# A change to a kernel

A Trainium2 kernel in raw Bass. Each change is traced through the code before it is run; then its result is given, and at the end why.

## The inputs

The reference program's inputs, by name, type and shape:

~~~text
x: float32 [8, 128, 512]
ctx_1024: float32 [8, 2048, 512]
L0_xattn_Wq: float32 [512, 16, 64]
L0_xattn_bq: float32 [16, 64]
L0_xattn_Wk: float32 [512, 16, 64]
L0_xattn_bk: float32 [16, 64]
L0_xattn_Wv: float32 [512, 16, 64]
L0_xattn_bv: float32 [16, 64]
L0_xattn_Wo: float32 [16, 64, 512]
L0_xattn_bo: float32 [512]
L0_attn_Wq: float32 [512, 512]
L0_attn_bq: float32 [512]
L0_attn_Wk: float32 [512, 512]
L0_attn_bk: float32 [512]
L0_attn_Wv: float32 [512, 512]
L0_attn_bv: float32 [512]
L0_attn_Wo: float32 [512, 512]
L0_attn_bo: float32 [512]
L0_ffn_wg: float32 [512, 8]
L0_ffn_W1: float32 [8, 512, 2048]
L0_ffn_b1: float32 [8, 2048]
L0_ffn_W2: float32 [8, 2048, 512]
L0_ffn_b2: float32 [8, 512]
~~~

## The kernel

This version passes the check below. Parts that the changes do not touch are left out, as marked.

~~~python
import concourse.bass as bass
from concourse import mybir
from contextlib import ExitStack
F32 = mybir.dt.float32
F32R = mybir.dt.float32r
I32 = mybir.dt.int32
U32 = mybir.dt.uint32
ALU = mybir.AluOpType
ACT = mybir.ActivationFunctionType
AX = mybir.AxisListType
P = 128
B = 8
D = 512
DT = D // P
TOK = B * P
S = 2048
ST = S // P
XH, DK = 16, 64
XG = 4
NCH = S // 512
EPS = 1e-5
# ... lines 22 to 24 left out
def cross_attention(nc, ctx, wk_split, wv_split, q_split, bk, ident, o_parts, row_scale, used, batches=B):
# ... lines 26 to 30 left out
    def fill_no(m, last=False):
# ... lines 32 to 35 left out
    with es:
        sb = lambda n, s, d: es.enter_context(nc.sbuf_tensor(n, s, d))
        ps = lambda n, s, d: es.enter_context(nc.psum_tensor(n, s, d))
        sem = lambda n: new_semaphore(nc, n, used)
# ... lines 40 to 42 left out
        wk = sb("wk_pairs", [P, 2, 2, DT, P], F32R)
        wv = sb("wv_group", [P, 2, DT, 256], F32R)
# ... lines 45 to 53 left out
        scale = sb("scale", [P, XH], F32)
# ... lines 55 to 82 left out
        def q_load(sp, b, g, i):
            for u in range(2):
                sp.dma_start(q[64 * u:64 * u + 64, i, :, :].bitcast(F32),
                             q_split[bass.ds((4 * g + i) * DK, DK), b, :, :]).then_inc(q_in[i], 16)
        def wv_load(sp, g):
            for n in range(2):
                sp.dma_start(wv[:, n, :, :].bitcast(F32), wv_split[n, :, :, 256 * g:256 * g + 256]).then_inc(wv_in, 16)
        def wk_load(sp, g, p):
            c = 256 * g + 128 * p
            for n in range(2):
                sp.dma_start(wk[:, p, n, :, :].bitcast(F32), wk_split[n, :, :, c:c + P]).then_inc(wk_in[p], 16)
# ... lines 94 to 96 left out
        def _(sp):
            def batch(b, last):
# ... lines 99 to 124 left out
                with nc.allow_non_contiguous_dma(reason="one number per token and head"):
                    sp.dma_start(row_scale[b, :, :], scale[:, :]).then_inc(scale_out, 16)
# ... lines 127 to 155 left out
        def _(pe):
# ... lines 157 to 200 left out
            def transpose(b, h, j):
                pe.wait_ge(exped, 64 * b + 4 * h + j + 1)
                if h or j:
                    pe.wait_ge(pt_lo, 64 * b + 4 * h + j)
                for k in range(4):
                    last = nc.tensor.transpose(pT[:, k, :], probs[:, P * (4 * j + k):P * (4 * j + k) + P], ident[:, :])
                last.then_inc(transposed, 1)
# ... lines 208 to 220 left out
            def batch(b, last):
# ... lines 222 to 245 left out
                weigh(b, XH - 1, 3)
            for u in range(ST):
# ... lines 248 to 250 left out
                else:
                    pe.wait_ge(ctx_in[u], 16)
                    for t in range(DT):
                        last = nc.tensor.transpose(pJ[:, u, P * t:P * t + P], stage[:, u, P * t:P * t + P], ident[:, :])
# ... lines 255 to 265 left out
        def _(act):
            def fill_hi_ctx(no, bk_, u):
                act.wait_ge(filled, no + 1)
                nc.scalar.copy(ctx_hi[:, :, P * u:P * u + P],
                               pJ[:, bk_, :].rearrange("p (t s) -> p t s", t=DT)).then_inc(fill_hi, 1)
            def fill_hi_vk(no, bk_, g, i, j):
                act.wait_ge(filled, no + 1)
                if i < 2:
                    n = 2 * (4 * i + j)
                    nc.scalar.copy(values[:, g % 2, n:n + 2, :, 0:DK],
                                   pJ[:, bk_, :].rearrange("p (s h k) -> p s h k", s=2, h=4)).then_inc(fill_hi, 1)
                    return
                for a in range(2):
                    x = 2 * (i - 2) + a
                    last = nc.scalar.activation(keys[0:DK, x, 512 * j:512 * j + 512], pJ[DK * a:DK * a + DK, bk_, :],
                                                ACT.Identity, bias=bk_sb[:, 4 * g + x:4 * g + x + 1])
                last.then_inc(fill_hi, 1)
            def exp(b, h, c):
# ... lines 284 to 286 left out
                nc.scalar.activation(probs[:, 512 * c:512 * c + 512], pS[:, 512 * c:512 * c + 512], ACT.Exp,
                                     bias=neg_max[:, h % 2:h % 2 + 1],
                                     accum_out=sums[:, h % XH, c:c + 1]).then_inc(exped, 1)
            def copy_o(b, h):
                act.wait_ge(weighed, 64 * b + 4 * h + 4)
                act.wait_ge(o_added, 16 * b + h + 1)
                nc.scalar.copy(o_copy[:, :], pO[:, 0:2 * P]).then_inc(o_copied, 1)
            def batch(b, last):
                for g in range(XG):
                    more = not (last and g == XG - 1)
                    for i in range(4):
                        h = 4 * g + i
                        for j in range(4):
# ... lines 300 to 307 left out
                            nc.scalar.copy(probsT[:, j % 2, :, 0, :], pT[:, :, :]).then_inc(pt_hi, 1)
# ... lines 309 to 321 left out
                copy_o(b, XH - 1)
# ... lines 323 to 335 left out
        def _(dve):
            def fill_lo_ctx(no, bk_, u):
                dve.wait_ge(fill_hi, no + 1)
                nc.vector.tensor_tensor(ctx_lo[:, :, P * u:P * u + P],
                                        pJ[:, bk_, :].rearrange("p (t s) -> p t s", t=DT),
                                        ctx_hi[:, :, P * u:P * u + P].bitcast(F32), ALU.subtract).then_inc(fill_lo, 1)
            def fill_lo_vk(no, bk_, g, i, j):
                dve.wait_ge(fill_hi, no + 1)
                if i < 2:
                    n = 2 * (4 * i + j)
                    nc.vector.tensor_tensor(values[:, g % 2, n:n + 2, :, DK:2 * DK],
                                            pJ[:, bk_, :].rearrange("p (s h k) -> p s h k", s=2, h=4),
                                            values[:, g % 2, n:n + 2, :, 0:DK].bitcast(F32),
                                            ALU.subtract).then_inc(fill_lo, 1)
                    return
                for a in range(2):
                    x = 2 * (i - 2) + a
                    last = nc.vector.scalar_tensor_tensor(
                        out=keys[DK:P, x, 512 * j:512 * j + 512], in0=pJ[DK * a:DK * a + DK, bk_, :],
                        scalar=bk_sb[:, 4 * g + x:4 * g + x + 1],
                        in1=keys[0:DK, x, 512 * j:512 * j + 512].bitcast(F32), op0=ALU.add, op1=ALU.subtract)
# ... lines 357 to 366 left out
            def row_sum(b, h):
# ... lines 368 to 370 left out
                if h == 0:
                    dve.wait_ge(scale_out, 16 * b + 16)
                nc.vector.reciprocal(scale[:, h:h + 1], total[:, h:h + 1]).then_inc(scaled, 1)
            def batch(b, last):
                for g in range(XG):
                    more = not (last and g == XG - 1)
                    for i in range(4):
                        h = 4 * g + i
                        for j in range(4):
                            m = 16 * g + 4 * i + j
                            k = m - FIRST_CTX
                            turn = not last and 0 <= k < ST // 2
                            if turn:
                                fill_lo_ctx(PRO + PER * b + ctx_no(2 * k), ctx_no(2 * k) % 2, 2 * k)
                            dve.wait_ge(pt_hi, 64 * b + 4 * h + j + 1)
                            nc.vector.tensor_tensor(probsT[:, j % 2, :, 1, :], pT[:, :, :],
                                                    probsT[:, j % 2, :, 0, :].bitcast(F32),
                                                    ALU.subtract).then_inc(pt_lo, 1)
                            if turn:
                                fill_lo_ctx(PRO + PER * b + ctx_no(2 * k + 1), ctx_no(2 * k + 1) % 2, 2 * k + 1)
                            if j == 0 and h:
                                add_o(b, h - 1)
                            if j == 0:
                                row_sum(b, h)
                            if j == 1 and (more or i < 3):
                                maxima(b, h + 1)
                            if more:
                                fill_lo_vk(PRO + PER * b + fill_no(m, last), fill_no(m) % 2, (g + 1) % XG, i, j)
                add_o(b, XH - 1)
            dve.sem_inc(o_added, 1)
            dve.sem_inc(o_out[0], 16)
            dve.sem_inc(o_out[1], 16)
            dve.sem_inc(scale_out, 16)
            dve.wait_ge(bias_in, 16)
            for u in range(ST):
                fill_lo_ctx(u, u % 2, u)
            for m in range(16):
                fill_lo_vk(ST + m, m % 2, 0, m // 4, m % 4)
            maxima(0, 0)
            if batches > 1:
                with dve.Fori(0, batches - 1) as b:
                    batch(b, False)
            batch(batches - 1, True)
def chain(eng, done):
    count = [0]
    def step(ins):
        count[0] += 1
        ins.then_inc(done, 1)
        eng.wait_ge(done, count[0])
    return step
def norm_steps(nc, dve, step, x, stats, mv, t):
    step(nc.vector.bn_stats(stats[:, t, :], x[:, t, :]))
    step(nc.vector.bn_aggr(mv[:, t, :], stats[:, t, :]))
def prepare(nc, x, wq, bq, wk, wv, ident, wk_split, wv_split, q_split, used):
    es = ExitStack()
    with es:
# ... lines 427 to 438 stand in the diff
        mv = sb("p_mv", [P, B, 2], F32)
        veps = sb("p_veps", [P, B], F32)
        std = sb("p_std", [P, B], F32)
        rstd = sb("p_rstd", [P, B], F32)
        q32 = sb("p_q32", [P, 2, 512], F32)
# ... lines 444 to 450 stand in the diff
        made = sem("p_made")
        step_done = sem("p_step")
# ... lines 453 to 459 stand in the diff
        q_hi, q_parts = sem("p_qhi"), sem("p_qparts")
        w_hi, w_lo = sem("p_whi"), sem("p_wlo")
# ... lines 462 to 481 stand in the diff
            sp.wait_ge(w_out, 64)
            for n in range(2):
                sp.wait_ge(q_out[n], 16 * 8)
        @block.gpsimd
        def _(pool):
            nc.gpsimd.memset(ident[:, :], 0.0).then_inc(made, 1)
# ... lines 488 to 511 stand in the diff
                    dve.wait_ge(q_out[n % 2], 16 * (n // 2))
                q4 = q32[:, n % 2, :].rearrange("p (b t) -> p b t", b=4)
                nc.vector.tensor_copy(qb[:, n % 2, :, 0, :], q4).then_inc(q_hi, 1)
                dve.wait_ge(q_hi, n + 1)
                nc.vector.tensor_tensor(qb[:, n % 2, :, 1, :], q4, qb[:, n % 2, :, 0, :].bitcast(F32),
# ... lines 517 to 560 stand in the diff
def self_attention(nc, x, xo, x_bv, x_bo, o_parts, row_scale, wq, bq, wk, bk, wv, bv, wo, bo, ident, x1, used):
    es = ExitStack()
    with es:
        sb = lambda n, s, d, e=es: e.enter_context(nc.sbuf_tensor(n, s, d))
        ps = lambda n, s, d, e=es: e.enter_context(nc.psum_tensor(n, s, d))
        sem = lambda n: new_semaphore(nc, n, used)
        BF16 = mybir.dt.bfloat16
        v_sb = sb("s_v", [P, B, D], F32)
        AT = sb("s_AT", [P, NM, P], F32)
        s_ = sb("s_rowsum", [P, NM], F32)
        ls = sb("s_ls", [P, NM], F32)
        NQ = NM // 4
        def four(n):
            return slice(4 * n, 4 * n + 4)
        def over(t, n):
            return t[:, four(n)].unsqueeze(2).to_broadcast([P, 4, P])
        half = ExitStack()
        w_p = sb("s_wp", [P, 3, 2, DT, D], F32R, half)
        q_sb = sb("s_q", [P, DT, TOK], F32, half)
        k_sb = sb("s_k", [P, DT, TOK], F32, half)
        bqk = sb("s_bqk", [P, 2, DT], F32, half)
        bq8 = sb("s_bq8", [P, DT], F32, half)
        bvb = sb("s_bv", [P, D], F32, half)
        mv = sb("s_mv", [P, B, 2], F32, half)
        rstd = sb("s_rstd", [P, B], F32, half)
        with half:
            with ExitStack() as s1:
                xo_sb = sb("a_xo", [P, XH // 2, D], F32, s1)
                ua = sb("a_ua", [P, 2, 2, XH // 2, P], F32, s1)
                us = sb("a_us", [P, XH // 2, P], F32, s1)
                oT = sb("a_oT", [P, 2, XH // 2, P], F32, s1)
                rs = sb("a_rs", [P, B, XH], F32, s1)
                rsx = sb("a_rsx", [P, XH // 2, P], F32, s1)
                xbo = sb("a_xbo", [P, D], F32, s1)
                xbv = sb("a_xbv", [P, XH // 2], F32, s1)
                w_raw = sb("a_w", [P, DT, D], F32, s1)
                stats = sb("a_stats", [P, B, 6], F32, s1)
                veps = sb("a_veps", [P, B], F32, s1)
                std = sb("a_std", [P, B], F32, s1)
                pR = ps("a_pR", [P, 2, 2, 4, P], F32, s1)
                pY = ps("a_pY", [P, 2, D], F32, s1)
                pB = ps("a_pB", [P, D], F32, s1)
                xs_in, xo_in, rs_in, c_in = (sem(n) for n in ("a_xs_in", "a_xo_in", "a_rs_in", "a_c_in"))
                w_in, w_hi, w_lo = sem("a_w_in"), sem("a_w_hi"), sem("a_w_lo")
                u_in = [sem("a_u_in0"), sem("a_u_in1")]
                widened, spread, added, merged = sem("a_widened"), sem("a_spread"), sem("a_added"), sem("a_merged")
                bias_made, bias_ready = sem("a_bias_made"), sem("a_bias_ready")
                projected, xb_done = sem("a_projected"), sem("a_xb")
                step_done, var_ready, std_ready = sem("a_step"), sem("a_var"), sem("a_std")
                x1_done = sem("a_x1")
                block = s1.enter_context(nc.Block())
                @block.sync
                def _(sp):
                    def u_load(b):
                        for n in range(2):
                            for u in range(2):
                                sp.dma_start(ua[DK * u:DK * u + DK, b % 2, n, :, :],
                                             o_parts[b].rearrange("(a u) k t -> u k a t", u=2)[u, DK * n:DK * n + DK, :, :]
# ... lines 619 to 626 left out
                    for out, src in ((xbo, x_bo), (bvb, bv)):
                        sp.dma_start(out[:, :], src.rearrange("(a d) -> a d", a=1).to_broadcast([P, D])).then_inc(c_in, 16)
                    u_load(1)
                    sp.dma_start(x1[:, :, :], x.rearrange("b p d -> p b d")).then_inc(xs_in, 16)
                    for b in range(2, B):
                        sp.wait_ge(added, b - 1)
                        u_load(b)
                        if b % 2 == 0:
                            n = b // 2 - 1
                            if n:
                                sp.wait_ge(w_lo, n)
                            sp.dma_start(w_raw[:, :, :], (wq, wk, wv)[n].rearrange("(t p) d -> p t d", p=P)).then_inc(w_in, 16)
                    sp.wait_ge(w_in, 48)
                @block.tensor
                def _(pe):
                    def spread_scales(b):
# ... lines 643 to 645 left out
                        for a in range(XH // 2):
                            last = nc.tensor.transpose(pR[:, b % 2, a // 4, a % 4, :], rsx[:, a, :], ident[:, :])
# ... lines 648 to 650 left out
                    for a in range(XH // 2):
                        last = nc.tensor.matmul(pB[:, :], xbv[:, a:a + 1].to_broadcast([P, P]), xo_sb[:, a, :],
                                                start=a == 0, stop=a == XH // 2 - 1)
                    last.then_inc(bias_made, 1)
                    for b in range(B):
# ... lines 656 to 660 left out
                        for a in range(XH // 2):
                            last = nc.tensor.matmul(pY[:, b % 2, :], oT[:, b % 2, a, :], xo_sb[:, a, :],
                                                    start=a == 0, stop=a == XH // 2 - 1)
                        last.then_inc(projected, 1)
                @block.gpsimd
                def _(pool):
                    for b in range(B):
# ... lines 668 to 672 left out
                        if b == 0:
                            pool.wait_ge(bias_ready, 1)
                            pool.wait_ge(xs_in, 16)
                        nc.gpsimd.tensor_tensor(x1[:, b, :], x1[:, b, :], xbo[:, :], ALU.add).then_inc(xb_done, 1)
                        if b in (3, 5, 7):
                            n = b // 2 - 1
                            pool.wait_ge(w_hi, n + 1)
                            nc.gpsimd.tensor_tensor(w_p[:, n, 1, :, :], w_raw[:, :, :], w_p[:, n, 0, :, :].bitcast(F32),
                                                    ALU.subtract).then_inc(w_lo, 1)
                @block.vector
                def _(dve):
                    step = chain(dve, step_done)
                    def residual(b):
# ... lines 686 to 689 left out
                        norm_steps(nc, dve, step, x1, stats, mv, b)
                    for b in range(B):
# ... lines 692 to 695 left out
                        nc.vector.tensor_tensor(oT[:, b % 2, :, :], us[:, :, :],
                                                pR[:, b % 2, :, :, :].rearrange("p a b t -> p (a b) t"), ALU.mult).then_inc(merged, 1)
                        if b == 0:
                            dve.wait_ge(c_in, 64)
                            dve.wait_ge(bias_made, 1)
                            nc.vector.tensor_tensor(xbo[:, :], pB[:, :], xbo[:, :], ALU.add).then_inc(bias_ready, 1)
# ... lines 702 to 704 left out
                    nc.vector.tensor_scalar_add(veps[:, :], mv[:, :, 1], EPS).then_inc(var_ready, 1)
                    step(nc.vector.tensor_scalar(bq8[:, :], bqk[:, 0, :], DK ** -0.5, None, ALU.mult))
                    dve.wait_ge(std_ready, 1)
                    step(nc.vector.reciprocal(rstd[:, :], std[:, :]))
                @block.scalar
                def _(act):
                    act.wait_ge(rs_in, 16)
                    for b in range(B):
                        if b:
                            act.wait_ge(spread, b)
                        nc.scalar.copy(rsx[:, :, :].rearrange("p a (u k) -> p (a u) k", u=2),
                                       rs[:, b, :].unsqueeze(2).to_broadcast([P, XH, DK])).then_inc(widened, 1)
                        if b in (3, 5, 7):
                            n = b // 2 - 1
                            act.wait_ge(w_in, 16 * n + 16)
                            nc.scalar.copy(w_p[:, n, 0, :, :], w_raw[:, :, :]).then_inc(w_hi, 1)
                    act.wait_ge(var_ready, 1)
                    nc.scalar.activation(std[:, :], veps[:, :], ACT.Sqrt).then_inc(std_ready, 1)
            with ExitStack() as s2:
                lm = AT
                xn = sb("b_xn", [P, 2, D], F32, s2)
                xT = sb("b_xT", [P, 2, DT, TOK], F32R, s2)
                ex = sb("b_ex", [P, 2, 4, P], F32, s2)
                nm = sb("b_nm", [P, NM], F32, s2)
                pt = ps("b_pt", [P, 2, DT, P], F32, s2)
                pw = ps("b_pw", [P, 2, 512], F32, s2)
                pL = ps("b_pL", [P, 2, 4, P], F32, s2)
                normed, x_turned, x_hi, x_lo = (sem(n) for n in ("b_normed_x", "b_x_turned", "b_x_hi", "b_x_lo"))
                made, qk_out, v_out = sem("b_made"), sem("b_qk_out"), sem("b_v_out")
# ... lines 734 to 738 left out
                def _(pe):
                    def x_turn(t):
                        pe.wait_ge(normed, t + 1)
                        if t >= 2:
                            pe.wait_ge(x_lo, t - 1)
                        for c in range(DT):
                            last = nc.tensor.transpose(pt[:, t % 2, c, :], xn[:, t % 2, P * c:P * c + P], ident[:, :])
                        last.then_inc(x_turned, 1)
                    def queries_keys(n):
                        hf, s, a = n // 8, n // 4 % 2, n % 4
                        pe.wait_ge(x_lo, 4 * hf + 4)
                        if n >= 2:
                            pe.wait_ge(qk_out, n - 1)
                        for t in range(DT):
                            for k, (w, c) in enumerate(((0, 0), (0, 1), (1, 0))):
                                last = nc.tensor.matmul(pw[:, n % 2, :], w_p[:, s, w, t, P * a:P * a + P],
                                                        xT[:, c, t, 512 * hf:512 * hf + 512],
                                                        start=t + k == 0, stop=t == DT - 1 and k == 2)
                        last.then_inc(made, 1)
                    def values(b):
# ... lines 759 to 762 left out
                        for t in range(DT):
                            for k, (c, w) in enumerate(((0, 0), (1, 0), (0, 1))):
                                last = nc.tensor.matmul(pw[:, b % 2, :], xT[:, c, t, P * b:P * b + P], w_p[:, 2, w, t, :],
                                                        start=t + k == 0, stop=t == DT - 1 and k == 2)
                        last.then_inc(made, 1)
                    def score(n):
# ... lines 769 to 772 left out
                        for k in range(4):
                            h = 2 * k + n % 2
                            r = slice(DK * (h % 2), DK * (h % 2) + DK)
# ... lines 776 to 778 left out
                    for t in range(4):
                        x_turn(t)
                    for n in range(8):
                        queries_keys(n)
                        if n < 4:
                            x_turn(4 + n)
# ... lines 785 to 791 left out
                def _(act):
                    def hi(t):
                        act.wait_ge(x_turned, t + 1)
                        nc.scalar.copy(xT[:, 0, :, P * t:P * t + P], pt[:, t % 2, :, :]).then_inc(x_hi, 1)
                    def queries_keys(n):
                        hf, s, a = n // 8, n // 4 % 2, n % 4
                        act.wait_ge(made, n + 1)
                        nc.scalar.activation((q_sb, k_sb)[s][:, a, 512 * hf:512 * hf + 512], pw[:, n % 2, :], ACT.Identity,
                                             bias=bq8[:, a:a + 1] if s == 0 else bqk[:, 1, a:a + 1],
                                             scale=DK ** -0.5 if s == 0 else 1.0).then_inc(qk_out, 1)
# ... lines 802 to 806 left out
                    for t in range(4):
                        hi(t)
# ... lines 809 to 821 left out
                def _(dve):
# ... lines 823 to 830 left out
                    def normalise(t):
                        if t >= 2:
                            dve.wait_ge(x_turned, t - 1)
                        nc.vector.tensor_scalar(xn[:, t % 2, :], x1[:, t, :], mv[:, t, 0:1], rstd[:, t:t + 1],
                                                ALU.subtract, ALU.mult).then_inc(normed, 1)
                    def lo(t):
                        dve.wait_ge(x_hi, t + 1)
                        nc.vector.tensor_tensor(xT[:, 1, :, P * t:P * t + P], pt[:, t % 2, :, :],
                                                xT[:, 0, :, P * t:P * t + P].bitcast(F32), ALU.subtract).then_inc(x_lo, 1)
                    def values(b):
                        dve.wait_ge(made, 16 + b + 1)
# ... lines 842 to 860 left out
        with ExitStack() as s3:
# ... lines 862 to 867 left out
            with ExitStack() as s4:
# ... lines 869 to 874 left out
                normed, turned, maxed, exped = (sem(n) for n in ("c_normed", "c_turned", "c_maxed", "c_exped"))
# ... lines 876 to 885 left out
                def _(sp):
                    sp.dma_start(wo_sb[:, :, :], wo.rearrange("(t p) d -> p t d", p=P)).then_inc(wo_in, 16)
                    sp.dma_start(bo_sb[:, :], bo.rearrange("(a d) -> a d", a=1).to_broadcast([P, D])).then_inc(wo_in, 16)
                @block.gpsimd
                def _(pool):
                    def rows(n):
                        if n >= 2:
                            pool.wait_ge(turned, n - 1)
                        nc.gpsimd.tensor_tensor(la[:, n % 2, :, :], AT[:, four(n), :], over(ls, n), ALU.subtract).then_inc(normed, 1)
                    def t_third(n):
                        pool.wait_ge(t_part2, n + 1)
                        nc.gpsimd.tensor_tensor(at_p[:, 2, four(n), :], rest_t[:, n % 2, :, :], at_p[:, 1, four(n), :],
                                                ALU.subtract).then_inc(t_part3, 1)
                    each_step((rows, 0), (t_third, 3))
                @block.tensor
                def _(pe):
                    def turn(n):
                        pe.wait_ge(normed, n + 1)
# ... lines 904 to 907 left out
                        last.then_inc(turned, 1)
# ... lines 909 to 917 left out
                def _(act):
                    def exp(n):
                        act.wait_ge(maxed, n + 1)
                        for k in range(4):
                            m = 4 * n + k
                            last = nc.scalar.activation(AT[:, m, :], pLT[:, n % 2, k, :], ACT.Exp,
                                                        bias=nm2[:, m:m + 1], accum_out=tot[:, m:m + 1])
                        last.then_inc(exped, 1)
                    def t_first(n):
                        act.wait_ge(exped, n + 1)
                        nc.scalar.copy(at_p[:, 0, four(n), :], AT[:, four(n), :]).then_inc(t_part1, 1)
                    def a_second(n):
                        act.wait_ge(a_rest, n + 1)
                        nc.scalar.copy(a_p[:, 1, four(n), :], rest_a[:, n % 2, :, :]).then_inc(a_part2, 1)
                    def a_first(n):
                        act.wait_ge(a_turned, n + 1)
                        nc.scalar.copy(a_p[:, 0, four(n), :], pA[:, n % 2, :, :]).then_inc(a_part1, 1)
                    each_step((exp, 0), (a_second, 3), (a_first, 1), (t_first, 0))
                @block.vector
                def _(dve):
                    def maxima(n):
                        dve.wait_ge(turned, n + 1)
                        nc.vector.tensor_reduce(nm2[:, four(n)], pLT[:, n % 2, :, :], AX.X, ALU.max, negate=True).then_inc(maxed, 1)
                    def t_second(n):
# ... lines 942 to 944 left out
                        nc.vector.tensor_tensor(rest_t[:, n % 2, :, :], AT[:, four(n), :], at_p[:, 0, four(n), :],
                                                ALU.subtract).then_inc(t_rest, 1)
                        dve.wait_ge(t_rest, n + 1)
                        nc.vector.tensor_copy(at_p[:, 1, four(n), :], rest_t[:, n % 2, :, :]).then_inc(t_part2, 1)
                    def a_remainder(n):
# ... lines 950 to 952 left out
                        nc.vector.tensor_tensor(rest_a[:, n % 2, :, :], pA[:, n % 2, :, :], a_p[:, 0, four(n), :],
                                                ALU.subtract).then_inc(a_rest, 1)
                    def a_third(n):
                        dve.wait_ge(a_part2, n + 1)
                        nc.vector.tensor_tensor(a_p[:, 2, four(n), :], rest_a[:, n % 2, :, :], a_p[:, 1, four(n), :],
                                                ALU.subtract).then_inc(a_part3, 1)
                    each_step((maxima, 0), (a_third, 4), (a_remainder, 2), (t_second, 2))
            with ExitStack() as s5:
# ... lines 961 to 984 left out
                def _(dve):
                    def invert(it, no, g, sums, v32, v_p, ready):
# ... lines 987 to 992 left out
                        nc.vector.reciprocal(v32[:, s], tot[:, s]).then_inc(step_done, 1)
# ... lines 994 to 996 left out
                        nc.vector.tensor_tensor(left[:, s], v32[:, s], v_p[:, s, 0], ALU.subtract).then_inc(step_done, 1)
# ... lines 998 to 1000 left out
                        nc.vector.tensor_tensor(v_p[:, s, 2], left[:, s], v_p[:, s, 1], ALU.subtract).then_inc(ready, 1)
# ... lines 1002 to 1006 left out
                    nc.vector.tensor_tensor(c_p[:, :, 2], left[:, :], c_p[:, :, 1], ALU.subtract).then_inc(c_ready, NG)
# ... lines 1008 to 1012 left out
        with ExitStack() as s6:
# ... lines 1014 to 1017 left out
            pt = ps("d_pt", [P, 2, DT, P], F32, s6)
            pY = ps("d_pY", [P, 2, D], F32, s6)
            weighted, summed, scaled, turned = (sem(n) for n in ("d_weighted", "d_summed", "d_scaled", "d_turned"))
            turned_out, projected, added, biased = (sem(n) for n in ("d_tout", "d_proj", "d_added", "d_biased"))
# ... lines 1022 to 1033 left out
            def _(dve):
                def weight(b):
                    if b >= 2:
                        dve.wait_ge(summed, b - 1)
                    nc.vector.tensor_tensor(by_parity(cv[:, b % 2, :]), by_parity(v_sb[:, b, :]), spread(c32, b),
                                            ALU.mult).then_inc(weighted, 1)
# ... lines 1040 to 1044 left out
                for b in range(B):
# ... lines 1046 to 1048 left out
                    if b >= 2:
                        dve.wait_ge(turned, b - 1)
                    nc.vector.tensor_tensor(by_parity(o[:, b % 2, :]), by_parity(pO[:, b % 2, :]), spread(r32, b),
                                            ALU.mult).then_inc(scaled, 1)
# ... lines 1053 to 1056 left out
            def _(pe):
# ... lines 1058 to 1067 left out
                for b in range(B):
# ... lines 1069 to 1071 left out
                    if b >= 2:
                        pe.wait_ge(turned_out, b - 1)
                    for c in range(DT):
                        last = nc.tensor.transpose(pt[:, b % 2, c, :], o[:, b % 2, P * c:P * c + P], ident[:, :])
                    last.then_inc(turned, 1)
                    pe.wait_ge(turned_out, b + 1)
# ... lines 1078 to 1084 left out
            def _(act):
                for b in range(B):
                    act.wait_ge(turned, b + 1)
                    if b >= 2:
                        act.wait_ge(projected, b - 1)
                    nc.scalar.copy(oT[:, b % 2, :, :], pt[:, b % 2, :, :]).then_inc(turned_out, 1)
# ... lines 1091 to 1096 left out
def experts(nc, x2, wg, w1, b1, w2, b2, ident, buf, ybuf, out, used):
    es = ExitStack()
    with es:
        sb = lambda n, s, d, e=es: e.enter_context(nc.sbuf_tensor(n, s, d))
        ps = lambda n, s, d, e=es: e.enter_context(nc.psum_tensor(n, s, d))
        sem = lambda n: new_semaphore(nc, n, used)
        raw1 = sb("e_raw1", [P, 2, DT, 512], F32)
        raw2 = sb("e_raw2", [P, 2, 4, D], F32)
        w_in = [[sem(f"e_w{a}_in{n}") for n in range(2)] for a in (1, 2)]
# ... lines 1106 to 1111 left out
        def w1_load(eng, e, c):
            eng.dma_start(raw1[:, c % 2, :, :], w1[e].rearrange("(t p) f -> p t f", p=P)[:, :, 512 * c:512 * c + 512]
                          ).then_inc(w_in[0][c % 2], 16)
        def w2_load(eng, e, c):
            eng.dma_start(raw2[:, c % 2, :, :], w2[e].rearrange("(c t p) d -> p c t d", p=P, c=FC)[:, c, :, :]
                          ).then_inc(w_in[1][c % 2], 16)
        with ExitStack() as s1:
            xn = sb("g_xn", [P, B, D], F32, s1)
            xT = sb("g_xT", [P, 2, DT, P], F32, s1)
# ... lines 1121 to 1124 left out
            stats = sb("g_stats", [P, B, 6], F32, s1)
            mv = sb("g_mv", [P, B, 2], F32, s1)
            veps = sb("g_veps", [P, B], F32, s1)
            std = sb("g_std", [P, B], F32, s1)
            rstd = sb("g_rstd", [P, B], F32, s1)
# ... lines 1130 to 1147 left out
            pt = ps("g_pt", [P, 2, DT, P], F32, s1)
# ... lines 1149 to 1153 left out
            step_done, var_ready, std_ready = sem("g_step"), sem("g_var"), sem("g_std")
            normed, turned, turned_out, gated = (sem(n) for n in ("g_normed", "g_turned", "g_tout", "g_gated"))
# ... lines 1156 to 1176 left out
            def _(pool):
# ... lines 1178 to 1188 left out
                for t in range(B):
                    nc.gpsimd.indirect_dma_start(buf[:, :], bass.IndirectOffsetOnAxis(ap=slot[:, t:t + 1], axis=0),
                                                 xn[:, t, :], None).then_inc(sent, 16)
                pool.wait_ge(sent, 16 * B)
            @block.vector
            def _(dve):
# ... lines 1195 to 1198 left out
                nc.vector.tensor_scalar_add(veps[:, :], mv[:, :, 1], EPS).then_inc(var_ready, 1)
                dve.wait_ge(std_ready, 1)
                step(nc.vector.reciprocal(rstd[:, :], std[:, :]))
                for t in range(B):
                    nc.vector.tensor_scalar(xn[:, t, :], x2[:, t, :], mv[:, t, 0:1], rstd[:, t:t + 1],
                                            ALU.subtract, ALU.mult).then_inc(normed, 1)
# ... lines 1205 to 1208 left out
                nc.vector.tensor_tensor(lm[:, :, :], pg[:, :, :], over(mx), ALU.subtract).then_inc(shifted, 1)
# ... lines 1210 to 1236 left out
                nc.vector.tensor_tensor(weight[:, :], prob[:, :], valid[:, :], ALU.mult).then_inc(placed, 1)
            @block.scalar
            def _(act):
                act.wait_ge(var_ready, 1)
                nc.scalar.activation(std[:, :], veps[:, :], ACT.Sqrt).then_inc(std_ready, 1)
                for t in range(B):
                    act.wait_ge(turned, t + 1)
                    if t >= 2:
                        act.wait_ge(gated, t - 1)
                    nc.scalar.copy(xT[:, t % 2, :, :], pt[:, t % 2, :, :]).then_inc(turned_out, 1)
                act.wait_ge(b1_turned, 1)
                nc.scalar.copy(b1T[:, :], pb[:, 0:P]).then_inc(turned_out, 1)
                nc.scalar.copy(b2T[:, :], pb[:, P:P + E * DT]).then_inc(turned_out, 1)
# ... lines 1250 to 1252 left out
            def _(pe):
                pe.wait_ge(c_in, 48)
                def gate(t):
                    pe.wait_ge(turned_out, t + 1)
# ... lines 1257 to 1260 left out
                for t in range(B):
                    pe.wait_ge(normed, t + 1)
                    if t >= 2:
                        pe.wait_ge(turned_out, t - 1)
                    for c in range(DT):
                        last = nc.tensor.transpose(pt[:, t % 2, c, :], xn[:, t, P * c:P * c + P], ident[:, :])
                    last.then_inc(turned, 1)
# ... lines 1268 to 1271 left out
                nc.tensor.transpose(pb[:, P:P + E * DT], b2r[:, :], ident[0:E * DT, 0:E * DT]).then_inc(b1_turned, 1)
# ... lines 1273 to 1278 left out
        with ExitStack() as s2:
            NF = F // P
# ... lines 1281 to 1295 left out
            w_hi = [sem("f_w1_hi"), sem("f_w2_hi")]
            w_lo = [sem("f_w1_lo"), sem("f_w2_lo")]
            xt, x_hi, x_lo = sem("f_xt"), sem("f_x_hi"), sem("f_x_lo")
# ... lines 1299 to 1305 left out
            def lo_ready(eng, e, c):
                if c < 2:
                    eng.wait_ge(w_lo[1], 2 * e + c + 1)
# ... lines 1309 to 1318 left out
            def _(sp):
# ... lines 1320 to 1327 left out
                def body(e, first, final):
# ... lines 1329 to 1333 left out
                    if not final:
                        for c in range(2):
                            sp.wait_ge(w_lo[0], PAIRS * e + 2 * c + 6)
# ... lines 1337 to 1340 left out
                        for c in range(2):
                            sp.wait_ge(w_lo[0], PAIRS * e + PAIRS + 2 * c + 2)
# ... lines 1343 to 1347 left out
                for c in range(2):
                    sp.wait_ge(w_lo[0], 2 * c + 2)
# ... lines 1350 to 1357 left out
            def _(pe):
# ... lines 1359 to 1373 left out
                def body(e, first, final):
                    pe.wait_ge(x_lo, e + 1)
                    for n in range(PAIRS):
                        pe.wait_ge(w_lo[0], PAIRS * e + n + 1)
# ... lines 1378 to 1382 left out
                        for t in range(2):
                            f = 2 * n + t
                            for k in range(DT):
                                cols = slice(P * (f % 4), P * (f % 4) + P)
# ... lines 1387 to 1394 left out
                    for c in range(FC):
                        lo_ready(pe, e, c)
                        pe.wait_ge(h_lo, PAIRS * e + 2 * c + 4)
                        for d in range(DT):
                            if c == 0 and d % 2 == 0:
                                pe.wait_ge(up_sum, PAIRS * e + PAIRS - 1 + d // 2)
                            for k in range(4):
                                cols = slice(P * d, P * d + P)
# ... lines 1403 to 1410 left out
            def _(act):
                def split1(e, n, used):
                    c, cols = n // 2, slice(2 * P * (n % 2), 2 * P * (n % 2) + 2 * P)
                    act.wait_ge(w_in[0][c % 2], 16 * (2 * e + c // 2 + 1))
                    if used is not None:
                        act.wait_ge(up, used)
                    nc.scalar.copy(w1p[:, c % 2, 0, :, cols], raw1[:, c % 2, :, cols]).then_inc(w_hi[0], 1)
                def split2(e, c, used):
                    act.wait_ge(w_in[1][c % 2], 16 * (2 * e + c // 2 + 1))
                    if used is not None:
                        act.wait_ge(down, used)
                    nc.scalar.copy(w2p[:, c, 0, :, :], raw2[:, c % 2, :, :]).then_inc(w_hi[1], 1)
                def rows_hi(e):
                    act.wait_ge(xt, e + 1)
                    nc.scalar.copy(xe[:, :, 0, 0:CAP], ph[:, :, 0:CAP]).then_inc(x_hi, 1)
                def results_out(e):
                    act.wait_ge(y_back, e + 1)
                    act.wait_ge(y_out, 32 * e + 32)
                    nc.scalar.copy(y[:, 0, :], py[:, 2, :]).then_inc(y_first, 1)
                def body(e, first, final):
                    for n in range(PAIRS + 1):
                        if n < PAIRS:
                            act.wait_ge(up, PAIRS * e + n + 1)
                            nc.scalar.copy(mixed[:, n % 2, :, :], up_banks(n)[:, :, CAPP:2 * CAPP]).then_inc(up_mixed, 1)
                        if n == 0 and not first:
                            results_out(e - 1)
                        if n:
# ... lines 1438 to 1441 left out
                            for t in range(2):
                                last = nc.scalar.activation(h32[:, m % 2, t, :], pre[:, m % 2, t, :], ACT.Gelu,
                                                            bias=b1T[:, bass.ds(e * NF + 2 * m + t, 1)])
# ... lines 1445 to 1456 left out
                    for d in range(DT):
                        last = nc.scalar.activation(ymix[:, d, :], py[:, d, CAPP:2 * CAPP], ACT.Identity,
                                                    bias=b2T[:, bass.ds(e * DT + d, 1)])
# ... lines 1460 to 1469 left out
            def _(pool):
                def body(e, first, final):
                    for c in range(2, FC):
                        pool.wait_ge(w_hi[1], FC * e + c + 1)
                        nc.gpsimd.tensor_tensor(w2p[:, c, 1, :, :], raw2[:, c % 2, :, :],
                                                w2p[:, c, 0, :, :].bitcast(F32), ALU.subtract).then_inc(w2_late, 1)
                each_expert(pool, body)
            @block.vector
            def _(dve):
                def split1(e, n):
                    c, cols = n // 2, slice(2 * P * (n % 2), 2 * P * (n % 2) + 2 * P)
# ... lines 1481 to 1556 left out
def perceiver(nc, x, ctx_1024, xWq, xbq, xWk, xbk, xWv, xbv, xWo, xbo, aWq, abq, aWk, abk, aWv, abv, aWo, abo,
              wg, W1, b1, W2, b2, out):
    scratch = lambda name, shape: nc.dram_tensor(name, shape, F32, kind="Internal").ap()
    wk_split = scratch("wk_split", [2, P, DT, XH * DK])
    wv_split = scratch("wv_split", [2, P, DT, XH * DK])
# ... lines 1562 to 1567 left out
    with nc.sbuf_tensor("ident", [P, P], F32) as ident:
        prepare(nc, x, xWq, xbq, xWk, xWv, ident, wk_split, wv_split, q_split, used)
        cross_attention(nc, ctx_1024, wk_split, wv_split, q_split, xbk, ident, o_parts, row_scale, used)
        with nc.sbuf_tensor("x12", [P, B, D], F32) as x12:
# ... lines 1572 to 1593 left out
~~~

## The check

Each version is built for the chip and then run in the instruction-level simulator with its race detector on. The run must end, and the outputs must be finite and agree with the reference within bounds. A version can fail by a data race, a semaphore race, a deadlock, NaN or inf, wrong values, a read of memory that it has not written, or a refusal by the build. The simulator fills memory that was never written with NaN and refuses most reads of bytes that still belong to an earlier tile.

## Change 1, to the kernel above

~~~diff
--- before.py
+++ after.py
@@ -427,12 +427,13 @@
         sb = lambda n, s, d: es.enter_context(nc.sbuf_tensor(n, s, d))
         ps = lambda n, s, d: es.enter_context(nc.psum_tensor(n, s, d))
         sem = lambda n: new_semaphore(nc, n, used)
+        WX = XH * DK
         xs = sb("p_x", [P, B, D], F32)
-        xn = sb("p_xn", [P, B, D], F32)
-        xT = sb("p_xT", [P, DT, TOK], F32)
-        wq_sb = sb("p_wq", [P, DT, XH * DK], F32)
-        w_sb = sb("p_w", [P, 2, DT, XH * DK], F32)
-        w_part = sb("p_wpart", [P, 2, DT, XH * DK], F32R)
+        xn = sb("p_xn", [P, 2, D], F32)
+        xT = sb("p_xT", [P, 2, DT, TOK], F32R)
+        raw = sb("p_raw", [P, 2, DT, WX], F32)
+        wq_p = sb("p_wqp", [P, 2, DT, WX], F32R)
+        w_p = sb("p_wp", [P, 2, 2, DT, WX], F32R)
         bq_sb = sb("p_bq", [P, XH // 2], F32)
         bq8 = sb("p_bq8", [P, XH // 2], F32)
         stats = sb("p_stats", [P, B, 6], F32)
@@ -444,7 +445,8 @@
         qb = sb("p_qb", [P, 2, 4, 2, P], F32R)
         pt = ps("p_pt", [P, 2, 512], F32)
         pq = ps("p_pq", [P, 4, 512], F32)
-        x_in, wq_in, bq_in = sem("p_x_in"), sem("p_wq_in"), sem("p_bq_in")
+        x_in = [sem("p_x_in0"), sem("p_x_in1")]
+        wq_in, bq_in = sem("p_wq_in"), sem("p_bq_in")
         w_in = [sem("p_w_in0"), sem("p_w_in1")]
         w_out = sem("p_w_out")
         q_out = [sem("p_q_out0"), sem("p_q_out1")]
@@ -453,7 +455,8 @@
         var_ready, std_ready = sem("p_var"), sem("p_std_ready")
         normed = sem("p_normed")
         turned = sem("p_turned")
-        turned_out = sem("p_turned_out")
+        x_hi, x_lo = sem("p_x_hi"), sem("p_x_lo")
+        wq_hi, wq_lo = sem("p_wq_hi"), sem("p_wq_lo")
         bias_ready = sem("p_bias8")
         q_done = sem("p_qdone")
         q_copied = sem("p_qcopied")
@@ -462,20 +465,16 @@
         block = es.enter_context(nc.Block())
         @block.sync
         def _(sp):
-            sp.dma_start(xs[:, :, :], x.rearrange("b p d -> p b d")).then_inc(x_in, 16)
+            for hf in range(2):
+                sp.dma_start(xs[:, 4 * hf:4 * hf + 4, :], x[4 * hf:4 * hf + 4].rearrange("b p d -> p b d")).then_inc(x_in[hf], 16)
             with nc.allow_non_contiguous_dma(reason="the bias, once"):
                 sp.dma_start(bq_sb[:, :], bq.rearrange("(a u) k -> (u k) a", u=2)).then_inc(bq_in, 16)
-            sp.dma_start(wq_sb[:, :, :], wq.rearrange("(t p) h k -> p t (h k)", p=P)).then_inc(wq_in, 16)
-            for n, w in enumerate((wk, wv)):
-                sp.dma_start(w_sb[:, n, :, :], w.rearrange("(t p) h k -> p t (h k)", p=P)).then_inc(w_in[n], 16)
-            for n, out in enumerate((wk_split, wv_split)):
-                sp.wait_ge(w_lo, n + 1)
-                sp.dma_start(out[0], w_part[:, 0, :, :].bitcast(F32)).then_inc(w_out, 16)
-                sp.dma_start(out[1], w_part[:, 1, :, :].bitcast(F32)).then_inc(w_out, 16)
-                if n == 0:
-                    continue
+            sp.dma_start(raw[:, 0, :, :], wq.rearrange("(t p) h k -> p t (h k)", p=P)).then_inc(wq_in, 16)
+            sp.dma_start(raw[:, 1, :, :], wk.rearrange("(t p) h k -> p t (h k)", p=P)).then_inc(w_in[0], 16)
+            sp.wait_ge(wq_lo, 2)
+            sp.dma_start(raw[:, 0, :, :], wv.rearrange("(t p) h k -> p t (h k)", p=P)).then_inc(w_in[1], 16)
             for n in range(16):
-                pair, half = n // 2, n % 2
+                half, pair = n // 8, n % 8
                 sp.wait_ge(q_parts, n + 1)
                 sp.dma_start(q_split[P * pair:P * pair + P, 4 * half:4 * half + 4, :, :],
                              qb[:, n % 2, :, :, :].bitcast(F32)).then_inc(q_out[n % 2], 16)
@@ -488,24 +487,51 @@
             pool.wait_ge(made, 1)
             nc.gpsimd.affine_select(out=ident[:, :], in_=ident[:, :], compare_op=ALU.not_equal, fill=1.0,
                                     base=0, pattern=[[-1, P]], channel_multiplier=1).then_inc(made, 1)
+            for n, out in enumerate((wk_split, wv_split)):
+                pool.wait_ge(w_hi, n + 1)
+                nc.gpsimd.tensor_tensor(w_p[:, n, 1, :, :], raw[:, 1 - n, :, :], w_p[:, n, 0, :, :].bitcast(F32),
+                                        ALU.subtract).then_inc(w_lo, 1)
+                pool.wait_ge(w_lo, n + 1)
+                for k in range(2):
+                    pool.dma_start(out[k], w_p[:, n, k, :, :].bitcast(F32)).then_inc(w_out, 16)
         @block.vector
         def _(dve):
             step = chain(dve, step_done)
-            dve.wait_ge(x_in, 16)
+            def halves(t):
+                return slice(4 * t, 4 * t + 4)
+            def normalise(t):
+                if t >= 2:
+                    dve.wait_ge(turned, t - 1)
+                nc.vector.tensor_scalar(xn[:, t % 2, :], xs[:, t, :], mv[:, t, 0:1], rstd[:, t:t + 1],
+                                        ALU.subtract, ALU.mult).then_inc(normed, 1)
+            def lo(t):
+                dve.wait_ge(x_hi, t + 1)
+                nc.vector.tensor_tensor(xT[:, 1, :, P * t:P * t + P], pt[:, t % 2, :].rearrange("p (c s) -> p c s", c=DT),
+                                        xT[:, 0, :, P * t:P * t + P].bitcast(F32), ALU.subtract).then_inc(x_lo, 1)
+            def weights_lo(c):
+                dve.wait_ge(wq_hi, c + 1)
+                cols = slice(512 * c, 512 * c + 512)
+                nc.vector.tensor_tensor(wq_p[:, 1, :, cols], raw[:, 0, :, cols], wq_p[:, 0, :, cols].bitcast(F32),
+                                        ALU.subtract).then_inc(wq_lo, 1)
+            for hf in range(2):
+                dve.wait_ge(x_in[hf], 16)
+                for t in range(4):
+                    norm_steps(nc, dve, step, xs, stats, mv, 4 * hf + t)
+                nc.vector.tensor_scalar_add(veps[:, halves(hf)], mv[:, halves(hf), 1], EPS).then_inc(var_ready, 1)
+            for hf in range(2):
+                dve.wait_ge(std_ready, hf + 1)
+                step(nc.vector.reciprocal(rstd[:, halves(hf)], std[:, halves(hf)]))
+            normalise(0)
+            normalise(1)
+            weights_lo(0)
             for t in range(B):
-                norm_steps(nc, dve, step, xs, stats, mv, t)
-            nc.vector.tensor_scalar_add(veps[:, :], mv[:, :, 1], EPS).then_inc(var_ready, 1)
-            dve.wait_ge(std_ready, 1)
-            step(nc.vector.reciprocal(rstd[:, :], std[:, :]))
-            for t in range(B):
-                nc.vector.tensor_scalar(xn[:, t, :], xs[:, t, :], mv[:, t, 0:1], rstd[:, t:t + 1],
-                                        ALU.subtract, ALU.mult).then_inc(normed, 1)
-            dve.wait_ge(bq_in, 16)
-            nc.vector.tensor_scalar(bq8[:, :], bq_sb[:, :], DK ** -0.5, None, ALU.mult).then_inc(bias_ready, 1)
-            for n in range(2):
-                dve.wait_ge(w_hi, n + 1)
-                nc.vector.tensor_tensor(w_part[:, 1, :, :], w_sb[:, n, :, :], w_part[:, 0, :, :].bitcast(F32),
-                                        ALU.subtract).then_inc(w_lo, 1)
+                lo(t)
+                if t + 2 < B:
+                    normalise(t + 2)
+                if t == 3:
+                    dve.wait_ge(bq_in, 16)
+                    nc.vector.tensor_scalar(bq8[:, :], bq_sb[:, :], DK ** -0.5, None, ALU.mult).then_inc(bias_ready, 1)
+                    weights_lo(1)
             for n in range(16):
                 dve.wait_ge(q_copied, n + 1)
                 if n >= 2:
@@ -517,44 +543,61 @@
                                         ALU.subtract).then_inc(q_parts, 1)
         @block.scalar
         def _(act):
-            act.wait_ge(var_ready, 1)
-            nc.scalar.activation(std[:, :], veps[:, :], ACT.Sqrt).then_inc(std_ready, 1)
-            for t in range(B):
+            def hi(t):
                 act.wait_ge(turned, t + 1)
-                nc.scalar.copy(xT[:, :, P * t:P * t + P],
-                               pt[:, t % 2, :].rearrange("p (c s) -> p c s", c=DT)).then_inc(turned_out, 1)
-            act.wait_ge(w_in[0], 16)
-            nc.scalar.copy(w_part[:, 0, :, :], w_sb[:, 0, :, :]).then_inc(w_hi, 1)
-            act.wait_ge(w_in[1], 16)
-            act.wait_ge(w_out, 32)
-            nc.scalar.copy(w_part[:, 0, :, :], w_sb[:, 1, :, :]).then_inc(w_hi, 1)
-            act.wait_ge(bias_ready, 1)
+                nc.scalar.copy(xT[:, 0, :, P * t:P * t + P], pt[:, t % 2, :].rearrange("p (c s) -> p c s", c=DT)).then_inc(x_hi, 1)
+            def weights_hi(c):
+                act.wait_ge(wq_in, 16)
+                cols = slice(512 * c, 512 * c + 512)
+                nc.scalar.copy(wq_p[:, 0, :, cols], raw[:, 0, :, cols]).then_inc(wq_hi, 1)
+            for hf in range(2):
+                act.wait_ge(var_ready, hf + 1)
+                nc.scalar.activation(std[:, 4 * hf:4 * hf + 4], veps[:, 4 * hf:4 * hf + 4], ACT.Sqrt).then_inc(std_ready, 1)
+            weights_hi(0)
+            for t in range(4):
+                hi(t)
+            weights_hi(1)
+            hi(4)
             for n in range(16):
+                if n < 3:
+                    hi(5 + n)
+                if n in (4, 8):
+                    k = n // 4 - 1
+                    act.wait_ge(w_in[k], 16)
+                    nc.scalar.copy(w_p[:, k, 0, :, :], raw[:, 1 - k, :, :]).then_inc(w_hi, 1)
+                if n == 0:
+                    act.wait_ge(bias_ready, 1)
                 act.wait_ge(q_done, n + 1)
                 if n >= 2:
                     act.wait_ge(q_parts, n - 1)
                 nc.scalar.activation(q32[:, n % 2, :], pq[:, n % 4, :], ACT.Identity,
-                                     bias=bq8[:, n // 2:n // 2 + 1], scale=DK ** -0.5).then_inc(q_copied, 1)
+                                     bias=bq8[:, n % 8:n % 8 + 1], scale=DK ** -0.5).then_inc(q_copied, 1)
         @block.tensor
         def _(pe):
-            pe.wait_ge(made, 2)
-            for t in range(B):
+            def x_turn(t):
                 pe.wait_ge(normed, t + 1)
                 if t >= 2:
-                    pe.wait_ge(turned_out, t - 1)
+                    pe.wait_ge(x_lo, t - 1)
                 for c in range(DT):
-                    last = nc.tensor.transpose(pt[:, t % 2, P * c:P * c + P], xn[:, t, P * c:P * c + P], ident[:, :])
+                    last = nc.tensor.transpose(pt[:, t % 2, P * c:P * c + P], xn[:, t % 2, P * c:P * c + P], ident[:, :])
                 last.then_inc(turned, 1)
-            pe.wait_ge(wq_in, 16)
-            pe.wait_ge(turned_out, B)
+            pe.wait_ge(made, 2)
+            for t in range(6):
+                x_turn(t)
             for n in range(16):
-                pair, half = n // 2, n % 2
+                half, pair = n // 8, n % 8
+                pe.wait_ge(wq_lo, pair // 4 + 1)
+                pe.wait_ge(x_lo, 4 * half + 4)
                 if n >= 4:
                     pe.wait_ge(q_copied, n - 3)
                 for t in range(DT):
-                    last = nc.tensor.matmul(pq[:, n % 4, :], wq_sb[:, t, P * pair:P * pair + P],
-                                            xT[:, t, 512 * half:512 * half + 512], start=t == 0, stop=t == DT - 1)
+                    for k, (w, c) in enumerate(((0, 0), (0, 1), (1, 0))):
+                        last = nc.tensor.matmul(pq[:, n % 4, :], wq_p[:, w, t, P * pair:P * pair + P],
+                                                xT[:, c, t, 512 * half:512 * half + 512],
+                                                start=t + k == 0, stop=t == DT - 1 and k == 2)
                 last.then_inc(q_done, 1)
+                if n < 2:
+                    x_turn(6 + n)
 SH = 8
 NM = B * SH
 ITERS = 20
~~~

### Trace

1. The hunks in order.
 - Buffers: `xn` shrinks to two slots. `xT` gains a hi/lo axis in F32R. `raw` [P,2,4,1024] replaces `wq_sb` and `w_sb`. `wq_p` and `w_p` are new F32R splits.
 - Semaphores: `x_in` becomes a pair, `turned_out` gives way to `x_hi`/`x_lo`, and `wq_hi`/`wq_lo` are new.
 - SP: x is loaded in two halves, wk goes to `raw[:, 1]`, wv reuses `raw[:, 0]`, the split stores leave, and the order becomes `half, pair = n // 8, n % 8`.
 - Pool: the low weight parts and the four stores arrive here.
 - DVE: statistics by half, `normalise`, `lo`, `weights_lo`.
 - ACT: `hi`, `weights_hi`, with k/v splits at n = 4 and 8 and bias index `n % 8`.
 - PE: `x_turn`, and three-term matmuls.

2. Space per partition: `xs` 16 KiB, `xn` 4, `xT` 32, `raw` 32, `wq_p` 32, `w_p` 64, `q32` 4, `qb` 8. That makes 192 KiB. `ident` adds 512 bytes and the statistics a few hundred more, giving about 193 KiB. The Trainium skill's SBUF page gives about 208 KiB usable on this chip, so some 15 KiB remain. PSUM: `pt` takes 2 banks and `pq` 4, unchanged.

3. Statistics. Does any half read early? DVE waits `x_in[hf]` at 16, and each semaphore has one DMA of 16, so no mixed count can satisfy it. `norm_steps` goes through `step`, which waits after each instruction, so `mv` is complete before `veps[:, halves(hf)]` is written. ACT waits `var_ready` at 1, then 2, and its Sqrt touches only that half. DVE waits `std_ready` at 1, then 2, and the reciprocal is again a `step` with its own wait before `normalise` reads `rstd`. All four links are present.

4. `xn` slots. `normalise(2)` writes slot 0 and waits `turned` >= 1, which is transpose 0 done. `normalise(7)` writes slot 1 after `turned` >= 6, which is x_turn(5), the last reader of slot 1. PE reads slot t % 2 only after `normed` >= t+1. The shrink is covered.

5. `pt` banks. Can PE write while ACT or DVE reads? x_turn(2) waits `x_lo` >= 1. lo(0) itself waited `x_hi` >= 1, so both readers of bank 0 are finished. x_turn(7) waits `x_lo` >= 6, so lo(5) on bank 1 is done. ACT's hi(t) comes after `turned` t+1 and DVE's lo(t) after `x_hi` t+1, so hi and lo of one bank do not overlap. The PSUM collision rule of the Trainium skill, bank by quadrant, is thus met by semaphores.

6. The interleaving is the main deadlock suspicion. PE runs x_turn 0 to 5, then group n=0, x_turn(6), n=1, x_turn(7).
 - x_turn(5) needs `normed` 6 and `x_lo` 4. DVE's t=3 trip does lo(3), then normalise(5), which needs `turned` 4. ACT's hi(0..3) come after weights_hi(0), which needs only the wq load. These are reachable.
 - Still at t=3, DVE needs `bq_in` and `wq_hi` 2. ACT does weights_hi(1) straight after hi(3), with no wait on a later DVE step.
 - lo(4) needs hi(4), which follows weights_hi(1) and needs `turned` 5. lo(5) needs hi(5), at the top of ACT's n=0, needing `turned` 6.
 - ACT n=0 then waits `bias_ready`, issued at DVE t=3, and `q_done` 1. PE group 0 needs `wq_lo` 1 and `x_lo` 4, both already given.
 - x_turn(6) needs `normed` 7, from normalise(6) after lo(4), and `x_lo` 5. ACT n=1 does hi(6), releasing lo(6).
 - PE n=1 runs, then x_turn(7) needs `normed` 8, which is normalise(7) after lo(5), and `x_lo` 6. ACT n=2 calls hi(7) before its own wait `q_parts` >= 1, so lo(7) completes and DVE enters its q loop with `q_copied` already at 1 or more. No cycle appears.

7. Later trips. PE n=4 needs `wq_lo` 2 and `q_copied` 1. n=8 needs `x_lo` 8, the final count. n=15 waits `q_copied` 12, which frees bank 3 last used by n=11. ACT n=15 waits `q_parts` 14, releasing `q32` slot 1. SP sends n=15 after `q_parts` 16, and the printed DVE wait on `q_out[n % 2]` guards the reuse of `qb`.

8. `raw` reuse. Who last touches wq in slot 0 before wv arrives? ACT's weights_hi(0/1) precede DVE's weights_lo(0/1) through `wq_hi`, and SP waits `wq_lo` >= 2. Both readers are closed. wk lies in slot 1: ACT's k=0 reads `raw[:, 1]` after `w_in[0]`, and k=1 reads `raw[:, 0]` after `w_in[1]`. SP issues that wv load before its q loop, so ACT n=8 cannot block it. Pool reads `raw[:, 1 - n]` after `w_hi` n+1, which carries the load order through ACT.

9. Pool stores. Part 0 is complete at `w_hi`. Part 1 is covered by `pool.wait_ge(w_lo, n + 1)` before either DMA. Each n owns its own `w_p` slot, so the vanished `w_out` 32 wait has nothing left to protect. Four DMAs give 64, which SP's `w_out` 64 awaits before the block ends. `w_p[:, n, k]` is [P,4,1024], matching `out[k]`, with F32 on both sides.

10. Operands and values. Pool touches only SBUF. The three products hi·hi, hi·lo and lo·hi read F32R on both sides, each output is 512 wide in one bank, `start` fires only at t=k=0 and `stop` at t=3, k=2. `wq_p[:, w, t, P * pair:...]` needs columns up to 1023, and `pair // 4` names the 512-column part. Matmul reads wait `x_lo` 4 or 8, which implies hi as well. The bias `n % 8` equals `pair`, and SP stores to the same pair and half, so the new order is consistent end to end. The dropped lo·lo term is second order.

11. New names: `WX`, `halves`, `x_hi`, `x_lo`, `wq_hi` and `wq_lo` are all defined before use, and the printed lines of `prepare` show no remaining reader of `turned_out`, `wq_sb` or `w_part`. The body of `new_semaphore` is left out; four more semaphores by themselves show no overflow.

12. Weighing: no fault was followed to a failure. The riskiest new access is the wv load over `raw[:, 0]`, closed by `sp.wait_ge(wq_lo, 2)`; next is the interleaved hi/lo order, closed by hi(5 + n) standing ahead of ACT's other waits. The forecast is a pass, with a small remainder for lines left out.

Verdict before the run: it passes the check (chance of passing: 88 in 100).

### Result

The version passed the check.

## Why change 1 passed

A near version deadlocked:

~~~text
DeadlockException: Deadlock detected!
simulate(): machine quiescent with 37 timeline(s) still parked — deadlock:
  core 0 I-102: parked on SemWait { wait: SyncWait { sync_type: semaphore, id: 124, ant_name: Some("p_whi"), wait_mode: sem_ge_imm, wait_value: Some(1), wait_reg: None }, receive_overhead_ns: 35 }
  core 0 I-190: parked on SemWait { wait: SyncWait { sync_type: semaphore, id: 115, ant_name: Some("p_x_hi"), wait_mode: sem_ge_imm, wait_value: Some(8), wait_reg: None }, receive_overhead_ns: 7 }
[cut]
~~~

From that version to this one:

~~~diff
--- before.py
+++ after.py
@@ -558,7 +558,8 @@
                 hi(t)
             weights_hi(1)
+            hi(4)
             for n in range(16):
-                if n < 4:
-                    hi(4 + n)
+                if n < 3:
+                    hi(5 + n)
                 if n in (4, 8):
                     k = n // 4 - 1
~~~

The change could most easily have broken at the meeting of ACT's q loop and DVE's q loop. DVE starts its q loop only after `lo(7)`, which waits `x_hi` >= 8. The first `q_parts` increment therefore comes only after `hi(7)`. ACT at n = 2 waits `q_parts` >= 1. In this version `hi(4)` stands before the loop and `hi(5 + n)` runs for n < 3, so `hi(7)` is issued at the top of n = 2, ahead of that wait.

The near version called `hi(4 + n)` for n < 4, which puts `hi(7)` at n = 3. ACT at n = 2 then waits for a `q_parts` that DVE cannot give, because DVE waits for the eighth `x_hi`. The message shows this: I-190 is parked on `p_x_hi` >= 8, which is the wait in `lo(7)`. I-102 is parked on `p_whi` >= 1, Pool's first wait on `w_hi`, since ACT never reaches n = 4. The cut list does not print ACT's own wait; that it is `q_parts` >= 1 follows from the code. The deciding rule also comes from the code: each engine meets its waits in program order, so an increment that sits behind a wait depending on it never comes.

On a chip. No chip run of this version is shown, and a pass in the simulator leaves that open.

The trace in hindsight. The forecast was right. Step 6 decided it: "ACT n=2 calls hi(7) before its own wait `q_parts` >= 1", which is exactly the order that the near version lacked. Step 12 put the wv load over `raw[:, 0]` first and this order second, though the near version's run failed on the latter. The 192 KiB in step 2 recounts, as do the `turned`, `x_lo`, `q_copied` and `q_parts` values. Step 11 left the body of `new_semaphore` open; the pass settles that the four added semaphores fit in this build. It also settles that the build accepts the F32R operands and that the dropped lo·lo term stays within the bounds.

To carry over. When producer steps are interleaved into a consumer loop with two-slot waits, check that the last producer call stands ahead of the first wait whose increment the other engine gives only after all producer steps, by walking each engine's order with the real trip numbers.
